# A change to a kernel

A Trainium2 kernel in raw Bass. Each change is traced through the code before it is run; then its result is given, and at the end why.

## The inputs

The reference program's inputs, by name, type and shape:

~~~text
x: float32 [8, 512, 256]
ctx_1024: float32 [8, 1601, 256]
L0_xattn_Wq: float32 [256, 256]
L0_xattn_bq: float32 [256]
L0_xattn_Wk: float32 [256, 256]
L0_xattn_bk: float32 [256]
L0_xattn_Wv: float32 [256, 256]
L0_xattn_bv: float32 [256]
L0_xattn_Wo: float32 [256, 256]
L0_xattn_bo: float32 [256]
L0_ffn_wq: float32 [256, 256]
L0_ffn_wk: float32 [256, 256]
L0_ffn_wv: float32 [256, 256]
L0_ffn_wo: float32 [256, 256]
L0_ffn_w_router: float32 [256, 8]
L0_ffn_wg: float32 [8, 256, 704]
L0_ffn_wu: float32 [8, 256, 704]
L0_ffn_wd: float32 [8, 704, 256]
L0_ffn_g1: float32 [256]
L0_ffn_g2: float32 [256]
~~~

## The kernel

This version passes the check below. Parts that the changes do not touch are left out, as marked.

~~~python
import concourse.bass as bass
from concourse import mybir
from contextlib import ExitStack
F32 = mybir.dt.float32
BF16 = mybir.dt.bfloat16
I32 = mybir.dt.int32
U32 = mybir.dt.uint32
ALU = mybir.AluOpType
ACT = mybir.ActivationFunctionType
AX = mybir.AxisListType
P = 128
DIM = 256
KC = DIM // P
HEADS = 16
HD = DIM // HEADS
GH = 4
GROUPS = HEADS // GH
GR = GH * HD
SEQ = 512
QT = SEQ // P
CTX = 1601
EXPERTS = 8
# ... lines 23 to 25 left out
HHALF = HIDDEN // 2
# ... lines 27 to 35 left out
VW = 32
class Prog:
    def __init__(self, nc, stack, stage):
        self.nc, self.stack, self.stage, self.sems = nc, stack, stage, []
    def sb(self, name, shape, dt=F32):
        return self.stack.enter_context(self.nc.sbuf_tensor(self.stage + name, shape, dt))
    def ps(self, name, shape, dt=F32):
        return self.stack.enter_context(self.nc.psum_tensor(self.stage + name, shape, dt))
    def sem(self, name):
        self.sems.append(self.stack.enter_context(self.nc.semaphore(self.stage + name)))
        return self.sems[-1]
    def clear(self):
        for s in self.sems:
            self.nc.sync.sem_clear(s)
        self.nc.all_engine_barrier()
# ... lines 51 to 63 left out
            def _(sp):
                sp.dma_start(keep["constants"][:, :], w["constants"]).then_inc(consts_in, 16)
                for n in ("Wq", "Wk", "Wv", "Wo"):
                    sp.dma_start(raw[n][:, :, :], w[n].rearrange("(c p) i -> p c i", p=P)).then_inc(raw_in, 16)
            @block.scalar
            def _(act):
                for n in ("bq", "bk", "g1"):
                    act.dma_start(keep[n][:, :], w[n].rearrange("(c p) -> p c", p=P),
                                  allow_slow_non_contiguous=True).then_inc(small_in, 16)
                for n in ("bv", "bo", "g2"):
                    act.dma_start(keep[n][:, :], w[n].partition_broadcast(P)).then_inc(small_in, 16)
                for n in ("wq", "wk", "wv", "wo"):
                    act.dma_start(keep[n][:, :, :], w[n].rearrange("(c p) o -> p c o", p=P)).then_inc(small_in, 16)
                act.dma_start(keep["w_router"][:, :, :], w["w_router"].rearrange("(c p) e -> p c e", p=P))\
                   .then_inc(small_in, 16)
                act.wait_ge(small_in, 16 * 11)
                nc.scalar.mul(keep["bq"][:, :], keep["bq"][:, :], SCALE)
                for src, dst in (("wq", "wq_rot"), ("wk", "wk_rot")):
                    s = keep[src][:, :, :].rearrange("p c (h t d) -> p (c h) t d", t=2, d=HD // 2)
                    d = keep[dst][:, :, :].rearrange("p c (h t d) -> p (c h) t d", t=2, d=HD // 2)
                    nc.scalar.mul(d[:, :, 0, :], s[:, :, 1, :], -1.0)
                    last = nc.scalar.copy(d[:, :, 1, :], s[:, :, 0, :])
                last.then_inc(rot_ready, 1)
                act.wait_ge(rot_ready, 1)
            @block.tensor
            def _(pe):
                pe.wait_ge(consts_in, 16)
                pe.wait_ge(raw_in, 16 * 4)
                for k, n in enumerate(("Wq", "Wk", "Wv", "Wo")):
                    for i in range(KC):
                        for o in range(KC):
                            last = nc.tensor.transpose(turned[k][:, i, o * P:(o + 1) * P],
                                                       raw[n][:, o, i * P:(i + 1) * P], keep["ident"][:, :])
                    last.then_inc(turned_ready, 1)
            @block.vector
            def _(dve):
                nc.vector.memset(keep["ln_eps"][:, :], LN_EPS)
                nc.vector.memset(keep["rms_eps"][:, :], RMS_EPS)
                for k, n in enumerate(("WqT", "WkT", "WvT", "WoT")):
                    dve.wait_ge(turned_ready, k + 1)
                    nc.vector.tensor_copy(keep[n][:, :, :], turned[k][:, :, :])
                dve.wait_ge(consts_in, 16)
                for n in ("ident", "mask_q", "mask_kv", "before"):
                    last = nc.vector.tensor_copy(keep[n + "_b"][:, :], keep[n][:, :])
                last.then_inc(turned_kept, 1)
                dve.wait_ge(turned_kept, 1)
        p.clear()
def turns(eng, steps, parts):
    deep = max(lag for lag, _ in parts)
    for t in range(deep):
        for lag, part in parts:
            if t >= lag:
                part(t - lag)
    with eng.Fori(0, steps - deep) as i:
        for lag, part in parts:
            part(i + (deep - lag))
    for t in range(steps, steps + deep):
        for lag, part in parts:
            if t - lag < steps:
                part(t - lag)
class Norms:
# ... lines 125 to 144 left out
    def mean_square(self, nc, dve, rows):
# ... lines 146 to 150 left out
def with_next(eng, batches, N, body, ahead=1):
# ... lines 152 to 158 left out
def project_inputs(nc, ctx_in, x_in, k_parts, v_rows, q_parts, keep, batches):
    chunks = [(o, min(SEQ, CTX - o)) for o in range(0, CTX, SEQ)]
    CHUNKS = len(chunks)
    ITEMS = CHUNKS + 1
# ... lines 163 to 176 left out
    def steps(eng, body, ahead=1):
        with_next(eng, batches // 2, N, lambda now, later: body(Step(now), later and Step(later)), ahead)
    with ExitStack() as stack:
        p = Prog(nc, stack, "in_")
        rows = [p.sb(f"rows{i}", [P, QT, DIM]) for i in range(ITEMS)]
# ... lines 182 to 210 left out
        with nc.Block() as block:
            @block.sync
            def _(sp):
# ... lines 214 to 217 left out
                def load(st):
                    source, length = (x_in, SEQ) if st.tokens else (ctx_in, CTX)
                    src = source[bass.ds(st.row * length + st.start, st.size), :]
# ... lines 221 to 223 left out
                    else:
                        sp.dma_start(rows[st.item][0:st.size, 0, :], src).then_inc(rows_in[st.item], 16)
# ... lines 226 to 251 left out
                for s in v_sent:
                    sp.wait_ge(s, VSENT * (batches * (CHUNKS // 2) + 1))
                for s in sent:
                    sp.wait_ge(s, SENT * (batches + 1))
            @block.tensor
            def _(pe):
                pe.sem_inc(k_done, 2)
                def turn(st):
# ... lines 260 to 264 left out
                    src = normed if st.tokens else rows[st.item]
# ... lines 266 to 292 left out
            def _(dve):
                for i in range(2):
                    nc.vector.memset(vpad[i][:, :, :, HD:VW], 0.0).then_inc(pads, 1)
                dve.wait_ge(pads, 2)
                for i in range(2):
                    nc.vector.memset(vpad[i][:, :, :, HD:HD + 1], 1.0).then_inc(pads, 1)
# ... lines 299 to 307 left out
                def moments(row):
                    dve.wait_ge(rows_in[CHUNKS], (row + 1) * 16)
                    norm.moments(nc, dve, rows[CHUNKS]).then_inc(mv_ready, 1)
# ... lines 311 to 342 left out
            def _(act):
                act.sem_inc(high_ready, 1)
                def step(st, later):
                    act.wait_ge(k_done, st.n + 3)
                    act.wait_ge(rest_ready, st.n + 1)
                    act.wait_ge(sent[st.item], (st.row + 1) * SENT)
                    bias, scale = (keep["bq"], SCALE) if st.tokens else (keep["bk"], 1.0)
                    for i in range(KC):
                        for dst in (full[st.par], parts[st.item][0]):
                            last = nc.scalar.activation(dst[:, i, 0:st.size], ps_k[:, i, 0:st.size], ACT.Identity,
                                                        bias=bias[:, i:i + 1], scale=scale)
                    last.then_inc(high_ready, 1)
                    if st.item == 0:
                        act.wait_ge(mv_ready, st.row + 1)
                        nc.scalar.activation(norm.std[:, :], norm.mv[:, :, 1], ACT.Sqrt, bias=keep["ln_eps"][:, :])\
                           .then_inc(std_ready, 1)
                steps(act, step)
            @block.gpsimd
            def _(pool):
                pool.sem_inc(low_ready, 2)
                def step(st, later):
                    mid, low = parts[st.item][1:]
                    pool.wait_ge(rest_ready, st.n + 3)
                    pool.sem_inc(pool_turn, 1)
                    nc.gpsimd.tensor_copy(mid[:, :, 0:st.size], rest[st.par][:, :, 0:st.size]).then_inc(mid_ready, 1)
                    pool.wait_ge(mid_ready, st.n + 1)
                    nc.gpsimd.tensor_tensor(low[:, :, 0:st.size], rest[st.par][:, :, 0:st.size],
# ... lines 370 to 376 stand in the diff
    RING = 8
    LAG = 5
    BUFS = 4
    VBUFS = 4 if causal else 2
    if causal:
        pieces = [(j, q, [(0, (q + 1) * P)]) for j in range(GH) for q in range(QT)]
        PIECES = 1
    else:
        span = -(-kv // 4)
# ... lines 386 to 396 left out
    with ExitStack() as stack:
# ... lines 398 to 407 left out
        ob = [p.sb(f"out_buf{i}", [P, SEQ]) for i in range(2)]
        ps_s = [p.ps(f"ps_s{i}", [P, 2, SEQ]) for i in range(2)]
        ps_st = [p.ps(f"ps_st{i}", [P, SEQ]) for i in range(3)]
        ps_o = p.ps("ps_o", [P, SEQ])
# ... lines 412 to 424 left out
        pool_turn = p.sem("pool_turn")
# ... lines 426 to 431 stand in the diff
        def bank_age(s):
            return next(d for d in range(1, 6) if bank_of_step[(s - d) % STEPS] == bank_of_step[s])
        class Unit:
            def __init__(self, i, r):
                self.i, self.r = i, r
                self.n = i * 4 + r
# ... lines 438 to 443 stand in the diff
                self.vbuf = r % VBUFS
            def next(self, d):
                return Unit(self.i, self.r + d)
            def loads(self, bufs):
                return self.i * (4 // bufs) + self.r // bufs + 1
# ... lines 449 to 470 left out
        with nc.Block() as block:
            @block.sync
            def _(sp):
                def load_kq(v):
                    for r in range(PAIRS):
# ... lines 476 to 478 left out
                        sp.dma_start(qp[v.buf][r * HD:(r + 1) * HD, :, :],
                                     q_parts[v.batch, Q_PARTS[r], v.rows, :].rearrange("(j d) n -> d j n", d=HD))\
                          .then_inc(kq_in[v.buf], 16)
                def load_v(v):
                    if kv >= P:
                        sp.dma_start(va[v.vbuf][:, 0:kv // P, :],
                                     v_rows[v.batch, 0:kv // P * P, v.columns].rearrange("(t p) v -> p t v", p=P))\
                          .then_inc(v_in[v.vbuf], 16)
                    if kv % P:
                        sp.dma_start(va[v.vbuf][0:kv % P, kv // P, :], v_rows[v.batch, kv // P * P:kv, v.columns])\
# ... lines 489 to 495 stand in the diff
                            sp.wait_ge(pv_done, u.n * STEPS + RING)
# ... lines 497 to 500 left out
                        load_kq(u.next(3))
# ... lines 502 to 508 stand in the diff
                    load_v(Unit(0, r))
                unit(Unit(0, 0), units - 1, False)
                with sp.Fori(0, units // 4 - 1) as i:
                    for r in range(1, 5):
                        unit(Unit(i, r), 3)
                for r in range(1, 4):
# ... lines 515 to 521 stand in the diff
                pe.sem_inc(pv_done, RING)
                def maxima(what, v, k):
                    if what in ("piece", "piece0"):
                        j, q, spans = pieces[k]
                        bank = bank_of(v, k) if what == "piece" else k % 2
                        if k == 0:
                            pe.wait_ge(kq_in[v.buf], v.loads(BUFS) * KQ)
# ... lines 529 to 545 left out
                def scores(u, s):
                    t, j = s // GH, s % GH
                    rows = tiles[t][1]
# ... lines 549 to 556 left out
                def products(u, t):
                    rows = tiles[t][1]
                    q0 = t * P if causal else 0
                    if t == 0:
                        pe.wait_ge(v_in[u.vbuf], u.loads(VBUFS) * VLOADS)
                        pe.wait_ge(o_read, u.n + 1)
                    pe.wait_ge(exp_done, u.n * STEPS + t * GH + GH - 1 + 4)
# ... lines 564 to 656 left out
            def _(act):
# ... lines 658 to 661 left out
                def exponential(u, s):
                    t = s // GH
                    rows = tiles[t][1]
# ... lines 665 to 667 left out
                    nc.scalar.activation(pr[0:rows, (u.odd * STEPS + s) % RING, q0:SEQ],
                                         ps_st[bank_of_step[s]][0:rows, q0:SEQ], ACT.Exp).then_inc(exp_done, 1)
                def copy_max(v, last):
                    act.wait_ge(s_done, (v.n + 1) * SLOTS + (0 if last else KT))
                    act.wait_ge(m_rows_in, v.n * 16 + 1)
                    nc.scalar.copy(nm_rows[:, :], ps_s[bank_of_max(v, last)][0:3 * GH * QT, 0, 0:P // 2]
                                   .bitcast(BF16)).then_inc(m_read, 1)
                def send_max(v):
                    act.wait_ge(m_read, v.n + 1)
                    act.dma_start(qp[v.buf][SROWS:MROWS, :, :].rearrange("a j n -> a (j n)"), nm_rows[:, :])\
# ... lines 678 to 684 stand in the diff
                    for s in range(STEPS):
                        if s == LAG and before:
# ... lines 687 to 694 left out
                unit(Unit(0, 0), units - 1, False)
                with act.Fori(0, units // 4 - 1) as i:
                    for r in range(1, 5):
                        unit(Unit(i, r), 3)
                for r in range(1, 4):
# ... lines 700 to 741 stand in the diff
        x1 = p.sb("x1", [P, QT, DIM])
        h0 = p.sb("h0", [P, QT, DIM])
# ... lines 744 to 751 left out
        vpad = p.sb("v_pad", [P, QT, HEADS, VW])
        ps_o = p.ps("ps_o", [P, QT, DIM])
        ps_t = p.ps("ps_t", [P, KC, SEQ])
        ps_a = p.ps("ps_a", [P, KC, SEQ])
        ps_b = p.ps("ps_b", [P, KC, SEQ])
# ... lines 757 to 762 stand in the diff
        mv_ready = p.sem("mv_ready")
        std_ready = p.sem("std_ready")
# ... lines 765 to 785 left out
        with nc.Block() as block:
            @block.sync
# ... lines 788 to 794 stand in the diff
                def store_rows(b):
                    sp.wait_ge(h0_ready, b + 1)
                    for src, dst in ((x1, x1_rows), (h0, h0_rows)):
                        sp.dma_start(dst[bass.ds(b * SEQ, SEQ), :].rearrange("(t p) d -> p t d", p=P), src[:, :, :])\
# ... lines 799 to 816 left out
                turns(sp, batches, ((0, load), (4, store_k), (3, store_v), (2, store_rows), (3, store_q)))
                for i in range(2):
                    sp.wait_ge(sent[i], SENT * (batches + 1))
                sp.wait_ge(v_sent, 16 * (batches + 1))
# ... lines 821 to 826 stand in the diff
                        for i in range(KC):
                            last = nc.tensor.matmul(ps_o[:, t, :], on[:, i, t * P:(t + 1) * P], keep["WoT"][:, i, :],
                                                    start=(i == 0), stop=(i == KC - 1))
                    last.then_inc(o_done, 1)
                def turn_rows(b):
# ... lines 832 to 846 left out
                def q_products(b):
# ... lines 848 to 851 left out
                def v_product(b):
                    for t in range(QT):
                        for i in range(KC):
                            last = nc.tensor.matmul(ps_t[:, t // 2, t % 2 * DIM:(t % 2 + 1) * DIM],
# ... lines 856 to 862 stand in the diff
                nc.vector.memset(vpad[:, :, :, HD:VW], 0.0)
                dve.drain()
                nc.vector.memset(vpad[:, :, :, HD:HD + 1], 1.0).then_inc(pads, 1)
# ... lines 866 to 873 stand in the diff
                    dve.wait_ge(rows_sent, (b + 1) * 32)
                    nc.vector.tensor_tensor(x1[:, :, :], ps_o[:, :, :], xb[:, :, :], ALU.add).then_inc(x1_ready, 1)
                    dve.drain()
                    norm.moments(nc, dve, x1).then_inc(mv_ready, 1)
                def layer_norm(b):
                    dve.wait_ge(std_ready, b + 1)
                    nc.vector.reciprocal(norm.rstd[:, :], norm.std[:, :])
# ... lines 881 to 887 left out
                    norm.mean_square(nc, dve, h0).then_inc(ms_ready, 1)
                def rms_inverse(b):
                    dve.wait_ge(rms_ready, b + 1)
                    nc.vector.reciprocal(norm.rrms[:, :], norm.rms[:, :]).then_inc(rrms_ready, 1)
                def rope(w, b):
                    dve.wait_ge(rope_done, b * 2 + w + 1)
                    dve.wait_ge(full_ready[w], b + 1)
                    for i in range(KC):
                        nc.vector.tensor_tensor(t1[w][:, i, :], ps_a[:, i, :], keep["cos_" + "qk"[w]][:, :], ALU.mult)
                        last = nc.vector.tensor_tensor(t2[w][:, i, :], ps_b[:, i, :], keep["sin_" + "qk"[w]][:, :],
                                                       ALU.mult)
                    last.then_inc(rope_read, 1)
                def subtract_high(w, b):
                    dve.wait_ge(hi_ready[w], b + 1)
# ... lines 902 to 909 stand in the diff
                act.sem_inc(xr_ready, 1)
# ... lines 911 to 949 left out
            def _(pool):
                for s in (*full_ready, *low_ready, xb_ready):
                    pool.sem_inc(s, 1)
                def add_bias(b):
                    pool.wait_ge(x_came, (b + 1) * 16)
                    pool.wait_ge(x1_ready, b + 1)
# ... lines 956 to 965 left out
                                            ALU.subtract).then_inc(low_ready[w], 1)
# ... lines 967 to 978 stand in the diff
        h = p.sb("h", [P, QT, DIM])
# ... lines 980 to 982 left out
        norm = Norms(p)
# ... lines 984 to 993 stand in the diff
        ms_ready = p.sem("ms_ready")
# ... lines 995 to 1004 left out
        with nc.Block() as block:
            @block.sync
# ... lines 1007 to 1013 stand in the diff
                        sp.dma_start(dst[:, :, :], src[bass.ds(b * SEQ, SEQ), :].rearrange("(t p) d -> p t d", p=P))\
                          .then_inc(rows_in, 16)
                turns(sp, batches, ((1, load_rows), (0, load_attention)))
# ... lines 1017 to 1022 stand in the diff
                        for i in range(KC):
                            last = nc.tensor.matmul(ps_o[:, t, :], on[:, i, t * P:(t + 1) * P], keep["wo"][:, i, :],
                                                    start=(i == 0), stop=(i == KC - 1))
                    last.then_inc(o_done, 1)
                def turn_rows(b):
# ... lines 1028 to 1033 left out
                def router(b):
                    pe.wait_ge(hT_ready, b + 1)
                    pe.wait_ge(l_ready, b + 1)
                    for t in range(QT):
                        for i in range(KC):
# ... lines 1039 to 1052 stand in the diff
                    dve.wait_ge(y_ready, b + 1)
                    dve.wait_ge(hr_ready, b + 1)
                    nc.vector.tensor_tensor(h[:, :, :], ps_o[:, :, :], h0[:, :, :], ALU.add).then_inc(h_ready, 1)
                def mean_square(b):
                    dve.wait_ge(h_ready, b + 1)
                    norm.mean_square(nc, dve, h).then_inc(ms_ready, 1)
                def rms_inverse(b):
                    dve.wait_ge(rms_ready, b + 1)
                    nc.vector.reciprocal(norm.rrms[:, :], norm.rms[:, :]).then_inc(rrms_ready, 1)
# ... lines 1062 to 1068 stand in the diff
                act.sem_inc(hr_ready, 1)
                def root_mean_square(b):
# ... lines 1071 to 1094 left out
                act.wait_ge(y_sent, 16 * (batches + 1))
                act.wait_ge(hn_sent, 16 * (batches + 1))
            @block.gpsimd
            def _(pool):
                pool.sem_inc(y_ready, 1)
                pool.sem_inc(hn_ready, 1)
                def add(b):
                    pool.wait_ge(h_ready, b + 1)
                    pool.wait_ge(y_sent, (b + 1) * 16)
                    nc.gpsimd.tensor_tensor(y[:, :, :], x1[:, :, :], h[:, :, :], ALU.add).then_inc(y_ready, 1)
                def weigh(b):
                    pool.wait_ge(hr_ready, b + 2)
                    pool.wait_ge(turned, b + 1)
                    pool.wait_ge(hn_sent, (b + 1) * 16)
                    for t in range(QT):
                        last = nc.gpsimd.tensor_tensor(hn[:, t, :], hr[:, t, :], keep["g2"][:, :], ALU.mult)
                    last.then_inc(hn_ready, 1)
                turns(pool, batches, ((0, add), (0, weigh)))
        p.clear()
def route(nc, keep, tokens):
# ... lines 1115 to 1118 left out
    with ExitStack() as stack:
# ... lines 1120 to 1149 left out
        with nc.Block() as block:
            @block.vector
            def _(dve):
# ... lines 1153 to 1187 left out
                src, step = 0, 1
                while step < T:
# ... lines 1190 to 1192 left out
                    src, step = 1 - src, step * 2
# ... lines 1194 to 1217 left out
            def _(act):
                act.wait_ge(shifted, 1)
                nc.scalar.activation(probs[:, :, :], work[:, :, :], ACT.Exp).then_inc(exp_ready, 1)
            @block.tensor
            def _(pe):
                pe.wait_ge(chosen_ready, 1)
                nc.tensor.matmul(ps_rank[:, :, :].rearrange("p t e -> p (t e)"), keep["before_b"][:, :],
                                 chosen[:, :, :].rearrange("p t e -> p (t e)"), start=True, stop=True)
                nc.tensor.matmul(ps_total[:, :, :].rearrange("p t e -> p (t e)"), ones[:, :],
                                 chosen[:, :, :].rearrange("p t e -> p (t e)"), start=True, stop=True)\
                  .then_inc(ranks_done, 1)
        p.clear()
def scatter_rows(nc, hn_rows, in_sorted, wd, keep, tokens):
    T = tokens // P
    slots = keep["slots"]
    D = 4
    CH = -(-HHALF // P)
    with ExitStack() as stack:
        p = Prog(nc, stack, "scat_")
        rows = [[p.sb(f"token_rows{g}{k}", [P, DIM]) for k in range(D)] for g in range(2)]
# ... lines 1238 to 1244 left out
        with nc.Block() as block:
            @block.sync
            def _(sp):
                sp.sem_inc(done, 2)
                with sp.Fori(0, T // (2 * D)) as i:
                    for g in range(2):
                        sp.wait_ge(done, i * 2 + g + 1)
                        for k in range(D):
                            sp.dma_start(rows[g][k][:, :], hn_rows[bass.ds(((i * 2 + g) * D + k) * P, P), :])\
                              .then_inc(rows_in[g], 16)
            @block.scalar
            def _(act):
                full, rest = HHALF // P, HHALF % P
                with act.Fori(0, EXPERTS) as e:
                    for half in range(2):
                        src = wd[bass.ds(e, 1), half * HHALF:(half + 1) * HHALF, :].rearrange("e r n -> (e r) n")
                        at = (e * 2 + half) * (CH * DIM)
                        act.dma_start(keep["wd_sb"][:, bass.ds(at, full * DIM)].rearrange("p (c n) -> p c n", n=DIM),
                                      src[0:full * P, :].rearrange("(c p) n -> p c n", p=P)).then_inc(wd_in, 16)
                        act.dma_start(keep["wd_sb"][0:rest, bass.ds(at + full * DIM, DIM)],
                                      src[full * P:HHALF, :]).then_inc(wd_in, 16)
            @block.vector
            def _(dve):
                with dve.Fori(0, T // (2 * D)) as i:
                    for g in range(2):
                        dve.wait_ge(done, i * 2 + g + 1)
                        nc.vector.tensor_copy(index[g][:, :, :], slots[:, :, bass.ds((i * 2 + g) * D, D)])\
                          .then_inc(index_ready, 1)
            @block.gpsimd
            def _(pool):
# ... lines 1275 to 1277 left out
                def scatter(i, g):
# ... lines 1279 to 1281 left out
                    for k in range(D):
                        for c in range(2):
                            pool.indirect_dma_start(
                                out=in_sorted,
                                out_offset=bass.IndirectOffsetOnAxis(ap=index[g][:, c, k:k + 1], axis=0),
                                in_=rows[g][k][:, :], in_offset=None).then_inc(gone[g], 16)
# ... lines 1288 to 1297 left out
def experts(nc, in_sorted, out_sorted, keep, tiles):
# ... lines 1299 to 1301 left out
    with ExitStack() as stack:
        p = Prog(nc, stack, "moe_")
        rows = [p.sb(f"rows{i}", [P, DIM]) for i in range(2)]
# ... lines 1305 to 1342 left out
        with nc.Block() as block:
            @block.sync
            def _(sp):
# ... lines 1346 to 1348 left out
                def load(t):
                    sp.wait_ge(turned, t.n + 1)
                    sp.dma_start(rows[t.par][:, :], in_sorted[bass.ds(t.n * P, P), :]).then_inc(rows_in[t.par], 16)
                def store(t):
                    sp.wait_ge(y_ready, t.n + 2)
                    sp.dma_start(out_sorted[bass.ds(t.n * P, P), :], y[t.par][:, :]).then_inc(sent[t.par], 16)
# ... lines 1355 to 1365 left out
            def _(pe):
                pe.sem_inc(h_turned, 2)
                pe.sem_inc(down_done, 1)
                pe.wait_ge(keep["gate_up_in"], 16 * 2 * KC * EXPERTS)
                pe.wait_ge(keep["wd_in"], 16 * 4 * EXPERTS)
# ... lines 1371 to 1373 left out
                def turn_rows(t):
# ... lines 1375 to 1481 left out
def combine(nc, out_sorted, y_rows, out, keep, tokens):
    T = tokens // P
    slots, weights = keep["slots"], keep["pair_weights"]
    D = 4
    with ExitStack() as stack:
# ... lines 1487 to 1498 left out
        with nc.Block() as block:
            @block.sync
            def _(sp):
                def rows_of(a, i, g):
                    return a[bass.ds((i * 2 + g) * (D * P), D * P), :].rearrange("(t p) d -> p t d", p=P)
                def load(i, g):
                    sp.wait_ge(sent[g], (i + 1) * 16)
                    sp.dma_start(y[g][:, :, :], rows_of(y_rows, i, g)).then_inc(y_in[g], 16)
# ... lines 1507 to 1521 left out
            def _(pool):
                with pool.Fori(0, T // (2 * D)) as i:
                    for g in range(2):
                        pool.wait_ge(index_ready, i * 2 + g + 1)
                        pool.sem_inc(pool_turn, 1)
                        for k in range(D):
                            for c in range(2):
                                pool.indirect_dma_start(
                                    out=r[g][k][c][:, :], out_offset=None, in_=out_sorted,
                                    in_offset=bass.IndirectOffsetOnAxis(ap=index[g][:, c, k:k + 1], axis=0))\
                                    .then_inc(got[g][k], 16)
            @block.vector
            def _(dve):
                def prepare(i, g):
                    at = (i * 2 + g) * D
                    nc.vector.tensor_copy(wt[g][:, :, :], weights[:, :, bass.ds(at, D)])
                    nc.vector.tensor_copy(index[g][:, :, :], slots[:, :, bass.ds(at, D)]).then_inc(index_ready, 1)
                def add(i, g):
                    dve.wait_ge(y_in[g], (i + 1) * 16)
                    for k in range(D):
                        dve.wait_ge(got[g][k], (i + 1) * 32)
                        nc.vector.scalar_tensor_tensor(out=y[g][:, k, :], in0=r[g][k][0][:, :],
                                                       scalar=wt[g][:, 0, k:k + 1], in1=y[g][:, k, :],
                                                       op0=ALU.mult, op1=ALU.add).then_inc(half_summed, 1)
# ... lines 1546 to 1557 left out
                for g in range(2):
                    add(T // (2 * D) - 1, g)
# ... lines 1560 to 1566 stand in the diff
    later = (i[None, :] > i[:, None]).astype(np.float32) * np.float32(MASKED)
    t = np.arange(SEQ, dtype=np.float32)
    inv_freq = 1.0 / 10000.0 ** (np.arange(0, HD, 2, dtype=np.float32) / HD)
    angle = np.einsum("i,j->ij", t, inv_freq.astype(np.float32)).astype(np.float32)
    cos = np.tile(np.cos(angle).T, (P // (HD // 2), 1)).astype(np.float32)
    sin = np.tile(np.sin(angle).T, (P // (HD // 2), 1)).astype(np.float32)
    e = np.arange(EXPERTS, dtype=np.float32)
    out = {
        "ident": np.eye(P, dtype=np.float32),
        "mask_q": later,
        "mask_kv": np.ascontiguousarray(later.T),
        "before": (i[:, None] < i[None, :]).astype(np.float32),
        "cos_q": cos * np.float32(SCALE), "sin_q": sin * np.float32(SCALE), "cos_k": cos, "sin_k": sin,
        "iota_left": np.tile(EXPERTS - e, (P, 1)),
# ... lines 1581 to 1586 stand in the diff
def zeros_beside(nc, in_sorted, stack, tiles, units):
    share = tiles // (units // 4)
    part = share // 3
    assert part * 3 * (units // 4) == tiles
    p = Prog(nc, stack, "zero_")
# ... lines 1592 to 1601 left out
    def last(pool):
        pool.wait_ge(zeroed, 16 * 3 * (units // 4))
    return p, (first, unit, last)
def gate_up_beside(nc, a, keep, p, units):
# ... lines 1606 to 1609 left out
    def unit(pool, e, r):
        n, c = ("wg", "wu")[r // 2], r % 2
        pool.dma_start(keep[n + "_sb"][:, bass.ds(e * (KC * HIDDEN) + c * HIDDEN, HIDDEN)],
                       a[n][bass.ds(e, 1), c * P:(c + 1) * P, :].rearrange("e p n -> p (e n)"))\
# ... lines 1614 to 1616 left out
def build(nc, a, out, batches=8):
    units = batches * GROUPS
    dram = lambda name, shape, dt=F32: nc.dram_tensor(name, shape, dt, kind="Internal").ap()
# ... lines 1620 to 1632 stand in the diff
    y_rows = dram("y_rows", [tokens, DIM])
    hn_rows = dram("hn_rows", [tokens, DIM])
    tiles = 2 * tokens // P + EXPERTS
    in_sorted = dram("in_sorted", [tiles * P, DIM])
    out_sorted = dram("out_sorted", [(tiles - 1) * P, DIM])
    with ExitStack() as stack:
        p = Prog(nc, stack, "top_")
        keep = {n: p.sb(f"keep_{n}", [P, KC, DIM]) for n in KEEP_SHAPES}
# ... lines 1641 to 1650 left out
        keep["w_router"] = p.sb("keep_w_router", [P, KC, EXPERTS])
        prepare_weights(nc, a, keep)
# ... lines 1653 to 1670 stand in the diff
        scatter_rows(nc, hn_rows, in_sorted, a["wd"], keep, tokens)
        experts(nc, in_sorted, out_sorted, keep, tiles - 1)
        combine(nc, out_sorted, y_rows, out, keep, tokens)
# ... lines 1674 to 1693 left out
~~~

## The check

Each version is built for the chip and then run in the instruction-level simulator with its race detector on. The run must end, and the outputs must be finite and agree with the reference within bounds. A version can fail by a data race, a semaphore race, a deadlock, NaN or inf, wrong values, a read of memory that it has not written, or a refusal by the build. The simulator fills memory that was never written with NaN and refuses most reads of bytes that still belong to an earlier tile.

## Change 1, to the kernel above

~~~diff
--- before.py
+++ after.py
@@ -370,7 +370,7 @@
                                             mid[:, :, 0:st.size], ALU.subtract).then_inc(low_ready, 1)
                 steps(pool, step)
         p.clear()
-def attention(nc, q_parts, k_parts, v_rows, out_rows, kv, causal, keep, units, beside=None):
+def attention(nc, q_parts, k_parts, v_rows, out_rows, den_rows, kv, causal, keep, units, beside=None):
     tiles = [(t, min(P, kv - t * P)) for t in range(-(-kv // P))]
     NT = len(tiles)
     STEPS = NT * GH
@@ -426,6 +426,7 @@
         o_read = p.sem("o_read")
         o_sent = [p.sem(f"o_sent{i}") for i in range(2)]
         KQ = 16 * 2 * PAIRS
+        OSENT = 16 * (GH + 1)
         VLOADS = 16 * ((1 if kv >= P else 0) + (1 if kv % P else 0))
         bank_of_step = [s % 3 for s in range(STEPS - 1)] + [1]
         assert STEPS % 3 == 1
@@ -438,6 +439,7 @@
                 self.batch = i + r // GROUPS
                 g = r % GROUPS
                 self.rows = slice(g * GR, (g + 1) * GR)
+                self.heads = slice(g * GH, (g + 1) * GH)
                 self.columns = slice(g * GH * VW, (g + 1) * GH * VW)
                 self.odd = r % 2
                 self.buf = r % BUFS
@@ -489,7 +491,10 @@
                           .then_inc(v_in[v.vbuf], 16)
                 def send_out(v):
                     sp.wait_ge(o_read, v.n + 2)
-                    sp.dma_start(out_rows[v.n, :, :], ob[v.odd][:, :]).then_inc(o_sent[v.odd], 16)
+                    for j in range(GH):
+                        sp.dma_start(out_rows[v.batch, v.rows.start + j * HD:v.rows.start + (j + 1) * HD, :],
+                                     ob[v.odd][j * VW:j * VW + HD, :]).then_inc(o_sent[v.odd], 16)
+                    sp.dma_start(den_rows[v.batch, v.heads, :], ob[v.odd][HD:P:VW, :]).then_inc(o_sent[v.odd], 16)
                 def unit(u, after, before=True):
                     if after >= VBUFS - 1:
                         if before:
@@ -502,7 +507,7 @@
                     if before:
                         send_out(u.next(-1))
                 for k in range(2):
-                    sp.sem_inc(o_sent[k], 16)
+                    sp.sem_inc(o_sent[k], OSENT)
                 for r in range(3):
                     load_kq(Unit(0, r))
                 for r in range(VBUFS - 1):
@@ -515,7 +520,7 @@
                     unit(Unit(units // 4 - 1, r), 3 - r)
                 send_out(Unit(units // 4 - 1, 3))
                 for k in range(2):
-                    sp.wait_ge(o_sent[k], 16 * (units // 2 + 1))
+                    sp.wait_ge(o_sent[k], OSENT * (units // 2 + 1))
             @block.tensor
             def _(pe):
                 pe.sem_inc(st_done, RING)
@@ -678,7 +683,7 @@
                        .then_inc(m_rows_in, 16)
                 def take_out(u):
                     act.wait_ge(pv_done, (u.n + 1) * STEPS + RING)
-                    act.wait_ge(o_sent[u.odd], u.loads(2) * 16)
+                    act.wait_ge(o_sent[u.odd], u.loads(2) * OSENT)
                     nc.scalar.copy(ob[u.odd][:, :], ps_o[:, :]).then_inc(o_read, 1)
                 def unit(u, after, before=True):
                     turned_at = [int(e[0]) for e in in_order(u, after) if e[1] == "turn"]
@@ -700,42 +705,16 @@
                     unit(Unit(units // 4 - 1, r), 3 - r)
                 take_out(Unit(units // 4 - 1, 3))
         p.clear()
-def invert_denominators(nc, out_rows, inverse, own, units):
-    n = units * GH
-    with ExitStack() as stack:
-        p = Prog(nc, stack, "inv_self_" if own else "inv_cross_")
-        den = p.sb("den", [n, SEQ])
-        inv = p.sb("inv", [n, SEQ])
-        den_in = p.sem("den_in")
-        inv_ready = p.sem("inv_ready")
-        inv_sent = p.sem("inv_sent")
-        with nc.Block() as block:
-            @block.sync
-            def _(sp):
-                src = out_rows.rearrange("u (j w) n -> u j w n", w=VW)[:, :, HD, :].rearrange("u j n -> (u j) n")
-                sp.dma_start(den[:, :], src).then_inc(den_in, 16)
-                sp.wait_ge(inv_ready, 1)
-                sp.dma_start(inverse, inv[:, :]).then_inc(inv_sent, 16)
-                sp.wait_ge(inv_sent, 16)
-            @block.vector
-            def _(dve):
-                dve.wait_ge(den_in, 16)
-                nc.vector.reciprocal(inv[:, :], den[:, :]).then_inc(inv_ready, 1)
-        p.clear()
-def load_attention_out(eng, out_rows, inverse, oT, inv, b, arrived):
-    for c in range(KC):
-        for u in range(GROUPS // KC):
-            src = out_rows[b * GROUPS + (c * (GROUPS // KC) + u), :, :].rearrange("(j w) n -> j w n", w=VW)
-            eng.dma_start(oT[u * GR:(u + 1) * GR, c, :], src[:, 0:HD, :]).then_inc(arrived, 16)
-        heads = HEADS // KC
-        src = inverse[bass.ds(b * HEADS + c * heads, heads), :].unsqueeze(1).broadcast_to([heads, HD, SEQ])
-        eng.dma_start(inv[:, c, :], src).then_inc(arrived, 16)
-ATT_LOADS = 16 * (GROUPS + KC)
-def project_self(nc, x_in, out_rows, inverse, x1_rows, h0_rows, q_parts, k_parts, v_rows, keep, batches):
+def load_attention_out(eng, out_rows, den_rows, oT, den, b, arrived):
+    eng.dma_start(oT[:, :, :], out_rows[b, :, :].rearrange("(c p) n -> p c n", p=P)).then_inc(arrived, 16)
+    eng.dma_start(den[:, :], den_rows[b, :, :]).then_inc(arrived, 16)
+ATT_LOADS = 16 * 2
+def project_self(nc, x_in, out_rows, den_rows, x1_rows, h0_rows, q_parts, k_parts, v_rows, keep, batches):
     with ExitStack() as stack:
         p = Prog(nc, stack, "slf_")
         oT = p.sb("oT", [P, KC, SEQ])
-        inv = p.sb("inv_rows", [P, KC, SEQ])
+        den = p.sb("denominators", [HEADS, SEQ])
+        inv = p.sb("inverse", [HEADS, SEQ])
         on = p.sb("o_normed", [P, KC, SEQ])
         x = p.sb("x_rows", [P, QT, DIM])
         xb = p.sb("x_biased", [P, QT, DIM])
@@ -757,6 +736,8 @@
         att_in = p.sem("att_in")
         x_came = p.sem("x_came")
         on_ready = p.sem("on_ready")
+        inv_ready = p.sem("inv_ready")
+        spread = p.sem("spread")
         xb_ready = p.sem("xb_ready")
         o_done = p.sem("o_done")
         x1_ready = p.sem("x1_ready")
@@ -788,7 +769,7 @@
             def _(sp):
                 def load(b):
                     sp.wait_ge(on_ready, b + 1)
-                    load_attention_out(sp, out_rows, inverse, oT, inv, b, att_in)
+                    load_attention_out(sp, out_rows, den_rows, oT, den, b, att_in)
                     sp.wait_ge(xb_ready, b + 1)
                     sp.dma_start(x[:, :, :], x_in[bass.ds(b * SEQ, SEQ), :].rearrange("(t p) d -> p t d", p=P))\
                       .then_inc(x_came, 16)
@@ -821,6 +802,14 @@
                 sp.wait_ge(rows_sent, 32 * (batches + 1))
             @block.tensor
             def _(pe):
+                def spread_inverse(b):
+                    pe.wait_ge(inv_ready, b + 1)
+                    pe.wait_ge(x1_ready, b + 1)
+                    for c in range(KC):
+                        last = nc.tensor.matmul(ps_o[:, c * 2:(c + 1) * 2, :].rearrange("p t d -> p (t d)"),
+                                                keep["spread"][0:HEADS, c * P:(c + 1) * P], inv[:, :],
+                                                start=True, stop=True)
+                    last.then_inc(spread, 1)
                 def out_product(b):
                     pe.wait_ge(on_ready, b + 2)
                     for t in range(QT):
@@ -856,7 +845,7 @@
                                                     xT[:, i, t * P:(t + 1) * P],
                                                     keep["wv"][:, i, :], start=(i == 0), stop=(i == KC - 1))
                     last.then_inc(v_done, 1)
-                turns(pe, batches, ((1, turn_rows), (0, out_product), (1, q_products), (1, v_product),
+                turns(pe, batches, ((0, spread_inverse), (1, turn_rows), (0, out_product), (1, q_products), (1, v_product),
                                     (1, k_products)))
             @block.vector
             def _(dve):
@@ -866,8 +855,14 @@
                 for s in (on_ready, x1_ready, rope_read, *rest_ready):
                     dve.sem_inc(s, 1)
                 def divide(b):
+                    dve.wait_ge(spread, b + 1)
+                    nc.vector.tensor_tensor(on[:, :, :], oT[:, :, :],
+                                            ps_o[:, :, :].rearrange("p (c t) d -> p c (t d)", c=KC),
+                                            ALU.mult).then_inc(on_ready, 1)
+                def invert(b):
                     dve.wait_ge(att_in, (b + 1) * ATT_LOADS)
-                    nc.vector.tensor_tensor(on[:, :, :], oT[:, :, :], inv[:, :, :], ALU.mult).then_inc(on_ready, 1)
+                    dve.wait_ge(spread, b)
+                    nc.vector.reciprocal(inv[:, :], den[:, :]).then_inc(inv_ready, 1)
                 def residual(b):
                     dve.wait_ge(o_done, b + 1)
                     dve.wait_ge(xb_ready, b + 2)
@@ -902,8 +897,8 @@
                     dve.wait_ge(low_ready[w], b + 1)
                     nc.vector.tensor_tensor(rest[w][:, :, :], full[w][:, :, :], parts[w][0][:, :, :], ALU.subtract)\
                       .then_inc(rest_ready[w], 1)
-                turns(dve, batches, ((3, lambda b: subtract_high(1, b)), (1, residual), (0, divide),
-                                     (2, lambda b: rope(0, b)), (1, layer_norm), (1, rms_inverse),
+                turns(dve, batches, ((3, lambda b: subtract_high(1, b)), (0, invert), (1, residual), (2, lambda b: rope(0, b)),
+                                     (0, divide), (1, layer_norm), (1, rms_inverse),
                                      (2, lambda b: subtract_high(0, b)), (2, lambda b: rope(1, b))))
             @block.scalar
             def _(act):
@@ -967,12 +962,13 @@
                 turns(pool, batches, ((3, lambda b: add_and_split(1, b)), (0, add_bias),
                                       (2, lambda b: add_and_split(0, b))))
         p.clear()
-def finish_self(nc, out_rows, inverse, x1_rows, h0_rows, y_rows, hn_rows, keep, batches):
+def finish_self(nc, out_rows, den_rows, x1_rows, h0_rows, y_rows, hn_rows, keep, batches):
     logits = keep["logits"]
     with ExitStack() as stack:
         p = Prog(nc, stack, "fin_")
         oT = p.sb("oT", [P, KC, SEQ])
-        inv = p.sb("inv_rows", [P, KC, SEQ])
+        den = p.sb("denominators", [HEADS, SEQ])
+        inv = p.sb("inverse", [HEADS, SEQ])
         on = p.sb("o_normed", [P, KC, SEQ])
         x1 = p.sb("x1", [P, QT, DIM])
         h0 = p.sb("h0", [P, QT, DIM])
@@ -984,10 +980,13 @@
         hT = p.sb("hT", [P, KC, SEQ])
         ps_o = p.ps("ps_o", [P, QT, DIM])
         ps_t = p.ps("ps_t", [P, KC, SEQ])
+        ps_b = p.ps("ps_b", [P, KC, SEQ])
         ps_l = p.ps("ps_l", [P, QT, EXPERTS])
         att_in = p.sem("att_in")
         rows_in = p.sem("rows_in")
         on_ready = p.sem("on_ready")
+        inv_ready = p.sem("inv_ready")
+        spread = p.sem("spread")
         o_done = p.sem("o_done")
         h_ready = p.sem("h_ready")
         y_ready = p.sem("y_ready")
@@ -1007,7 +1006,7 @@
             def _(sp):
                 def load_attention(b):
                     sp.wait_ge(on_ready, b + 1)
-                    load_attention_out(sp, out_rows, inverse, oT, inv, b, att_in)
+                    load_attention_out(sp, out_rows, den_rows, oT, den, b, att_in)
                 def load_rows(b):
                     sp.wait_ge(y_ready, b + 1)
                     for src, dst in ((x1_rows, x1), (h0_rows, h0)):
@@ -1017,6 +1016,14 @@
             @block.tensor
             def _(pe):
                 pe.sem_inc(turned, 1)
+                def spread_inverse(b):
+                    pe.wait_ge(inv_ready, b + 1)
+                    pe.wait_ge(on_ready, b + 1)
+                    for c in range(KC):
+                        last = nc.tensor.matmul(ps_b[:, c, :],
+                                                keep["spread"][0:HEADS, c * P:(c + 1) * P], inv[:, :],
+                                                start=True, stop=True)
+                    last.then_inc(spread, 1)
                 def out_product(b):
                     pe.wait_ge(on_ready, b + 2)
                     for t in range(QT):
@@ -1039,14 +1046,18 @@
                             last = nc.tensor.matmul(ps_l[:, t, :], hT[:, i, t * P:(t + 1) * P],
                                                     keep["w_router"][:, i, :], start=(i == 0), stop=(i == KC - 1))
                     last.then_inc(l_done, 1)
-                turns(pe, batches, ((2, turn_rows), (0, out_product), (2, router)))
+                turns(pe, batches, ((0, spread_inverse), (2, turn_rows), (0, out_product), (2, router)))
             @block.vector
             def _(dve):
                 dve.sem_inc(on_ready, 1)
                 dve.sem_inc(l_ready, 1)
                 def divide(b):
+                    dve.wait_ge(spread, b + 1)
+                    nc.vector.tensor_tensor(on[:, :, :], oT[:, :, :], ps_b[:, :, :], ALU.mult).then_inc(on_ready, 1)
+                def invert(b):
                     dve.wait_ge(att_in, (b + 1) * ATT_LOADS)
-                    nc.vector.tensor_tensor(on[:, :, :], oT[:, :, :], inv[:, :, :], ALU.mult).then_inc(on_ready, 1)
+                    dve.wait_ge(spread, b)
+                    nc.vector.reciprocal(inv[:, :], den[:, :]).then_inc(inv_ready, 1)
                 def residual(b):
                     dve.wait_ge(o_done, b + 1)
                     dve.wait_ge(rows_in, (b + 1) * 32)
@@ -1062,7 +1073,7 @@
                 def take_logits(b):
                     dve.wait_ge(l_done, b + 1)
                     nc.vector.tensor_copy(logits[:, bass.ds(b * QT, QT), :], ps_l[:, :, :]).then_inc(l_ready, 1)
-                turns(dve, batches, ((1, residual), (0, divide), (1, mean_square), (1, rms_inverse),
+                turns(dve, batches, ((0, invert), (1, residual), (0, divide), (1, mean_square), (1, rms_inverse),
                                      (3, take_logits)))
             @block.scalar
             def _(act):
@@ -1560,7 +1571,7 @@
         p.clear()
 CONSTANTS = (("ident", P), ("mask_q", P), ("mask_kv", P), ("before", P), ("cos_q", SEQ), ("sin_q", SEQ),
              ("cos_k", SEQ), ("sin_k", SEQ), ("iota_left", EXPERTS), ("iota_tile", 96), ("iota_count", 64),
-             ("lt8", EXPERTS * EXPERTS))
+             ("lt8", EXPERTS * EXPERTS), ("spread", DIM))
 def shape_constants():
     import numpy as np
     i = np.arange(P)
@@ -1581,6 +1592,7 @@
         "iota_tile": np.tile(np.arange(96, dtype=np.float32), (P, 1)),
         "iota_count": np.tile(np.arange(64, dtype=np.float32) * P, (P, 1)),
         "lt8": np.tile((e[None, :] < e[:, None]).astype(np.float32).reshape(1, -1), (P, 1)),
+        "spread": (np.arange(DIM)[None, :] // HD == i[:, None]).astype(np.float32),
     }
     assert [(n, v.shape[1]) for n, v in out.items()] == list(CONSTANTS)
     return {"constants": np.ascontiguousarray(np.concatenate(list(out.values()), axis=1), dtype=np.float32)}
@@ -1620,13 +1632,13 @@
     k_parts = dram("k_parts", [batches, 3, DIM, CTX], BF16)
     q_parts = dram("q_parts", [batches, 3, DIM, SEQ], BF16)
     v_rows = dram("v_rows", [batches, CTX, HEADS * VW])
-    out_rows = dram("out_rows", [units, P, SEQ])
-    inverse = dram("inverse", [units * GH, SEQ])
+    out_rows = dram("out_rows", [batches, DIM, SEQ])
+    den_rows = dram("den_rows", [batches, HEADS, SEQ])
     k2_parts = dram("k2_parts", [batches, 3, DIM, SEQ], BF16)
     q2_parts = dram("q2_parts", [batches, 3, DIM, SEQ], BF16)
     v2_rows = dram("v2_rows", [batches, SEQ, HEADS * VW])
-    out2_rows = dram("out2_rows", [units, P, SEQ])
-    inverse2 = dram("inverse2", [units * GH, SEQ])
+    out2_rows = dram("out2_rows", [batches, DIM, SEQ])
+    den2_rows = dram("den2_rows", [batches, HEADS, SEQ])
     tokens = batches * SEQ
     x1_rows = dram("x1_rows", [tokens, DIM])
     h0_rows = dram("h0_rows", [tokens, DIM])
@@ -1653,18 +1665,16 @@
         project_inputs(nc, a["ctx"], a["x"], k_parts, v_rows, q_parts, keep, batches)
         with ExitStack() as zeros_stack:
             z, beside = zeros_beside(nc, in_sorted, zeros_stack, tiles, units)
-            attention(nc, q_parts, k_parts, v_rows, out_rows, CTX, False, keep, units, beside)
+            attention(nc, q_parts, k_parts, v_rows, out_rows, den_rows, CTX, False, keep, units, beside)
             z.clear()
-        invert_denominators(nc, out_rows, inverse, False, units)
-        project_self(nc, a["x"], out_rows, inverse, x1_rows, h0_rows, q2_parts, k2_parts, v2_rows, keep, batches)
+        project_self(nc, a["x"], out_rows, den_rows, x1_rows, h0_rows, q2_parts, k2_parts, v2_rows, keep, batches)
         beside = gate_up_beside(nc, a, keep, p, units)
-        attention(nc, q2_parts, k2_parts, v2_rows, out2_rows, SEQ, True, keep, units, beside)
-        invert_denominators(nc, out2_rows, inverse2, True, units)
+        attention(nc, q2_parts, k2_parts, v2_rows, out2_rows, den2_rows, SEQ, True, keep, units, beside)
         keep["logits"] = p.sb("logits", [P, tokens // P, EXPERTS])
         keep["slots"] = p.sb("slots", [P, 2, tokens // P], I32)
         keep["pair_weights"] = p.sb("pair_weights", [P, 2, tokens // P])
         keep["tile_expert"] = p.sb("tile_expert", [P, tiles], I32)
-        finish_self(nc, out2_rows, inverse2, x1_rows, h0_rows, y_rows, hn_rows, keep, batches)
+        finish_self(nc, out2_rows, den2_rows, x1_rows, h0_rows, y_rows, hn_rows, keep, batches)
         route(nc, keep, tokens)
         keep["wd_in"] = p.sem("wd_in")
         keep["wd_sb"] = p.sb("wd_sb", [P, EXPERTS * 2 * -(-HHALF // P) * DIM])
~~~

### Trace

1. Hunks in diff order.
   - `attention` gains `den_rows`, `OSENT = 16 * (GH + 1)` = 80 and `self.heads`.
   - `send_out` makes four 16-partition stores and one strided store from `ob`. The seed, the final wait and `take_out` scale to 80.
   - `invert_denominators` goes. `load_attention_out` becomes two DMAs, with `ATT_LOADS` = 32.
   - `project_self`: `den` and `inv` of [16, 512], semaphores `inv_ready` and `spread`, `spread_inverse` into `ps_o`, and `divide` split into `invert` and `divide`. `rope(0)` moves ahead of `divide`.
   - `finish_self`: the same, with a new `ps_b`.
   - Constant `spread` of width 256; DRAM shapes and calls change.

2. Do the stores address correctly? For unit i=0, r=1: batch 0, g=1, `rows.start` = 64. j=3 writes channels 112..127 from `ob` partitions 96..111. For r=4: batch i+1, g=0. The last is `Unit(units // 4 - 1, 3)`: batch 7, channels 192..255. `ob[v.odd][HD:P:VW, :]` takes partitions 16, 48, 80, 112, which is four rows for `v.heads` of width four. The step sits in dim 0. The Trainium skill's DMA page warns about partition steps in later dims, and here none occur. Column HD of each 32-wide head is the 1.0 column, so these rows are the denominators.

3. Does `o_sent` still guard `ob`? Seed is 80. `take_out` of n=0 wants `loads(2) * 80` = 80; n=2 wants 160, the seed plus all five stores of n=0. The next send into that buffer follows `o_read`, hence this wait, so no later increment can fill in for a missing one. The end wants 80*(16+1) = 1360 at 32 units: seed plus 16 sends per buffer. Both counts agree.

4. With the inversion block gone, are the DRAM rows complete before the next stage? The closing `sp.wait_ge(o_sent[k], OSENT * (units // 2 + 1))` covers every store, `den_rows` included, and `p.clear()` has the all-engine barrier.

5. Layout of the load: `"(c p) n -> p c n"` puts channel c*128+p at `oT[p, c]`. The old code put unit 2c+u at partitions u*64, the same channel. `den` row is g*4+j. The constant is 1 where channel // 16 equals the row, so column c*128+p selects head (c*128+p)//16. Producer and consumer agree.

6. Are the new matmuls legal? Stationary is `keep["spread"][0:16, 128 columns]` and moving is `inv` [16, 512], both starting at partition 0 and both fp32. The output is [128, 512] fp32, 2 KiB. `ps_o[:, c*2:(c+1)*2, :]` is bytes c*2048 to c*2048+2047, one bank per c, with `start=True` alone in its bank. All 16 rows of `inv` are written by `reciprocal` of fully loaded `den`. Each output sums one value times 1 and fifteen times 0; the softmax sums are positive, so no inf meets the zeros. `divide` has one PSUM input and one SBUF input, which the Vector engine allows.

7. PSUM space: `project_self` has `ps_o`, `ps_t`, `ps_a`, `ps_b` at two banks each, eight, unchanged. `finish_self` has 2+2+2+1 = 7. In SBUF, `den` plus `inv` are 4 KiB, equal to the old `inv_rows`; the constant adds 1 KiB. The full total cannot be formed from the printed lines.

8. Does `spread_inverse` in `project_self` hit a live `ps_o`? For b=0, `x1_ready` is seeded 1 and the wait is 1. For b=3 it wants 4: residuals 0..2 have read `ps_o`. `divide(3)` waits `spread` 4. `out_product(3)` waits `on_ready` 5, seed plus divides 0..3, so the divide has finished reading before the product overwrites. `residual(3)` waits `o_done` 4. Every handover in these banks has a wait.

9. Are the SBUF buffers safe? `inv`: `invert(b)` waits `spread` >= b, so matmuls of b-1 are done. `den` and `oT`: `load(b)` waits `on_ready` b+1, meaning `divide(b-1)`, itself behind `invert(b-1)` through `spread`. `on`: `divide(b)` overwrites what `out_product(b-1)` read; `residual(b-1)` with `wait_ge(o_done, b)` stands ahead on the Vector queue in both stages. The two loads share `att_in`, but the wait takes the full 32 per batch and the next pair cannot start until then.

10. Does the new order deadlock in `project_self`? Trip t=0: load, `invert(0)`, `spread_inverse(0)`, `divide(0)`, `out_product(0)`. Middle t=5, Vector: `subtract_high(1,2)`, `invert(5)`, `residual(4)`, `rope(0,3)`, `divide(5)`. `divide(5)` needs `spread_inverse(5)`, behind `k_products(3)` at the end of PE trip 4. If `k_products(3)` needs `ps_a` freed by `rope(0,3)`, would that block? No: `rope(0,3)` stands before `divide(5)`, and its `q_products(3)` is in PE trip 4.

11. `invert(5)` now precedes `residual(4)`. It needs `load(5)`, whose first wait is `divide(4)`. SP trip 4 before it holds `load(4)` (needing `add_bias(3)`, hence `residual(2)`), `store_k(0)`, `store_v(1)`, `store_rows(2)`, `store_q(1)`; their printed producers are from Vector trip 4 or earlier. `residual(4)` wants `rows_sent` for rows 3, which SP sends in trip 5 after `load(5)`; that load's second wait is `add_bias(4)`, needing `residual(3)`. No cycle. On the tail, t=8 has no new `invert`, and `residual(7)` meets `o_done` 8.

12. `finish_self`, t=5: Vector `invert(5)`, `residual(4)`, `divide(5)`, `mean_square(4)`, `rms_inverse(4)`, `take_logits(2)`. PE: `spread_inverse(5)`, `turn_rows(3)`, `out_product(5)`, `router(3)`. `spread_inverse(5)` waits `on_ready` 6, `divide(4)` done, so `ps_b` is free. It follows `router(2)`... corrected by lag 2 at trip 4: yes, `router(2)`, which wants `l_ready` 3, `take_logits(1)` in Vector trip 4. SP `load_rows(4)` precedes `load_attention(5)` and wants `add(3)`, after `residual(3)` in trip 4. The Scalar order producing `hT_ready` is left out; a lag of two would put `hT` of batch 2 in trip 4.

13. Initial values: `inv_ready` and `spread` start at 0 and each has one incrementing engine; `invert(0)` waits for 0. `keep["spread"]` is filled with the other constants if the omitted setup follows `CONSTANTS`; the assertion in `shape_constants` matches ("spread", 256) in position.

14. Forecast: no fault found in printed lines. The riskiest access is the spread matmul into `ps_o`, closed by `pe.wait_ge(x1_ready, b + 1)` before it and `on_ready` b+2 after it. The remaining risk is the unseen Scalar order and the unsummed SBUF total.

Verdict before the run: it passes the check (chance of passing: 86 in 100).

### Result

The version passed the check. It also gave the right result on a Trainium2 chip.

## Why change 1 passed

A near version deadlocked:

~~~text
DeadlockException: Deadlock detected!
simulate(): machine quiescent with 38 timeline(s) still parked — deadlock:
  Core 0: PE waits for DVE, DVE waits for PE.
  The program has branches, so an instruction said to be still to come may never run.
  Core 0: PE is stuck at I-8306 (Matmult, kernel.py:832): slf_rope_read (Sem173) is 1 and must be >= 2. DVE I-8435 (TensorTensor, kernel.py:889) would add 1, 
~~~

From that version to this one (the hunks that bear on the fault; 3 others are left out):

~~~diff
--- before.py
+++ after.py
@@ -895,6 +898,6 @@
                     nc.vector.tensor_tensor(rest[w][:, :, :], full[w][:, :, :], parts[w][0][:, :, :], ALU.subtract)\
                       .then_inc(rest_ready[w], 1)
-                turns(dve, batches, ((3, lambda b: subtract_high(1, b)), (0, invert), (1, residual), (0, divide),
-                                     (2, lambda b: rope(0, b)), (1, layer_norm), (1, rms_inverse),
+                turns(dve, batches, ((3, lambda b: subtract_high(1, b)), (0, invert), (1, residual), (2, lambda b: rope(0, b)),
+                                     (0, divide), (1, layer_norm), (1, rms_inverse),
                                      (2, lambda b: subtract_high(0, b)), (2, lambda b: rope(1, b))))
             @block.scalar
~~~

The change could most easily have broken in the Vector order in `project_self`. Vector instructions and PE matmuls run in queue order: the PSUM page gives Vector a strict FIFO and keeps matmuls in program order.

- PE begins trip 2 with `spread_inverse(2)`, behind `k_products(0)` at the end of trip 1.
- `divide(2)` waits `spread` 3, so it cannot pass before `k_products(0)`.
- `rope(0,0)` is in Vector trip 2 and raises `rope_read` from its seed 1 to 2.

The near version put `divide(2)` ahead of `rope(0,0)`. Its message says PE is stuck because `slf_rope_read` "is 1 and must be >= 2", and that a Vector TensorTensor would add 1. The stuck matmul is likely the first of `k_products(0)`, and the Vector wait likely that of `divide(2)` on `spread`; neither is named. PE waited for the rope and Vector waited for PE.

Here `(2, lambda b: rope(0, b))` stands before `(0, divide)`, so the rope is reached first. It reads products of `q_products(0)`, already issued in PE trip 1, and the PE can go on to `spread_inverse(2)`. The deciding rule is queue order in the `turns` tuples, from the code and the message together. The three other hunks are not printed; they are left out as not bearing on the fault.

The trace in hindsight. The forecast was right. Step 10 decided it: it set `divide(5)` behind `k_products(3)`, asked whether that waits for `rope(0,3)`, and closed it with the rope's place before `divide(5)`. The near version met the same cycle at batch 0 with `divide(2)`. Step 10 supposed the wait in `k_products`, whose body is left out; the message supports it. Step 14 named the `ps_o` matmul as riskiest, though the known failure lay in the order of step 10. Steps 7, 12 and 13 leaned on left-out lines for total space, the Scalar order and the constants' setup; the pass settles these for this version, and the chip run gave the right result.

To carry over. When a step in a software-pipelined loop is split so that one engine now waits on another mid-trip, list for each new wait what precedes its producer on the other queue, and check that whatever frees that earlier work stands before the new wait.
